# A change to a kernel

A Trainium2 kernel in raw Bass. Each change is traced through the code before it is run; then its result is given, and at the end why.

## The inputs

From the reference program:

~~~python
kernel_name = 'mk_adj_ffn_d1_adj_256_5df999'
_drawn_inputs = setup_inputs
def setup_inputs(seed: int = 0):
    np.random.seed(seed)
    _w = jnp.asarray
    def _rec_inputs():
        import jax
        import jax.numpy as jnp
        _gk = jax.random.key(seed)
        x = -0.000929 + 1 * jax.random.normal(jax.random.fold_in(_gk, 1), (8192, 256), jnp.float32)
        _a = jax.random.bernoulli(jax.random.fold_in(_gk, 2), 0.00195312, (8192, 8192))
        _a = jnp.logical_or(_a, jnp.swapaxes(_a, -1, -2))
        _a = jnp.logical_or(_a, jnp.eye(8192, dtype=bool))
        adj = _a.astype(jnp.int32)
        return x, adj
    x, adj = _rec_inputs()
    def _L0_gnn_setup():
        import jax, jax.numpy as jnp
        import numpy as np
        N = 4096
        IN_F = 256
        OUT_F = 64
        HEADS = 4
        NEG_SLOPE = 0.2
        key = jax.random.key(seed)
        k1, k2, k3, k4 = jax.random.split(key, 4)
        x = jax.random.normal(k1, (N, IN_F), dtype=jnp.float32)
        W = jax.random.normal(k2, (HEADS, IN_F, OUT_F), dtype=jnp.float32) * (1.0 / np.sqrt(IN_F))
        a = jax.random.normal(k3, (HEADS, 2 * OUT_F), dtype=jnp.float32) * (1.0 / np.sqrt(2 * OUT_F))
        adj_matrix = jax.random.randint(k4, (N, N), 0, 2, dtype=jnp.int32)
        return {'x': x, 'W': W, 'a': a, 'adj_matrix': adj_matrix}
    _L0_gnn_all = _L0_gnn_setup()
    _L0_gnn_in = {k: v for k, v in _L0_gnn_all.items() if k in ('W', 'a', )}
    del _L0_gnn_all
    def _L0_ffn_setup():
        import jax, jax.numpy as jnp
        import numpy as np
        E = 8
        K = 2
        D = 256
        H = 512
        DOUT = 256
        EPS = 1e-05
        key = jax.random.key(seed)
        ks = jax.random.split(key, 9)
        s = 0.02
        return {'x': jax.random.normal(ks[0], (4, 8192, D), jnp.float32), 'gamma': 1.0 + 0.05 * jax.random.normal(ks[1], (D,), jnp.float32), 'beta': 0.05 * jax.random.normal(ks[2], (D,), jnp.float32), 'Wr': 0.01 * jax.random.normal(ks[3], (D, E), jnp.float32), 'br': jnp.zeros((E,), jnp.float32), 'W1': s * jax.random.normal(ks[4], (E, D, H), jnp.float32), 'b1': s * jax.random.normal(ks[5], (E, H), jnp.float32), 'W2': s * jax.random.normal(ks[6], (E, H, DOUT), jnp.float32), 'b2': s * jax.random.normal(ks[7], (E, DOUT), jnp.float32)}
    _L0_ffn_all = _L0_ffn_setup()
    _L0_ffn_in = {k: v for k, v in _L0_ffn_all.items() if k in ('gamma', 'beta', 'Wr', 'br', 'W1', 'b1', 'W2', 'b2', )}
    del _L0_ffn_all
    return {
        "x": x,
        "adj": adj,
        "L0_gnn_W": _L0_gnn_in["W"],
        "L0_gnn_a": _L0_gnn_in["a"],
        "L0_ffn_gamma": _L0_ffn_in["gamma"],
        "L0_ffn_beta": _L0_ffn_in["beta"],
        "L0_ffn_Wr": _L0_ffn_in["Wr"],
        "L0_ffn_br": _L0_ffn_in["br"],
        "L0_ffn_W1": _L0_ffn_in["W1"],
        "L0_ffn_b1": _L0_ffn_in["b1"],
        "L0_ffn_W2": _L0_ffn_in["W2"],
        "L0_ffn_b2": _L0_ffn_in["b2"],
    }
def setup_inputs(seed=0):
    import zlib
    import numpy as np
    out = dict(_drawn_inputs(seed))
    spreads = {'L0_ffn_br': (0.0, 0.1)}
    factors = {'L0_ffn_gamma': 5.943, 'L0_ffn_beta': 5.066, 'L0_ffn_b1': 8.0, 'L0_ffn_b2': 4.321}
    for name, (base, spread) in spreads.items():
        noise = np.random.default_rng([zlib.crc32(name.encode()), seed]).standard_normal(out[name].shape)
        drawn = base * np.exp(spread * noise) if base else spread * noise
        out[name] = jnp.asarray(drawn.astype(out[name].dtype))
    for name, factor in factors.items():
        out[name] = (out[name] * factor).astype(out[name].dtype)
    return out
~~~

## The kernel

This version passes the check below. Parts that the changes do not touch are left out, as marked.

~~~python
from contextlib import ExitStack
import concourse.bass as bass
from concourse import mybir
F32 = mybir.dt.float32
F32R = mybir.dt.float32r
BF16 = mybir.dt.bfloat16
F16 = mybir.dt.float16
F8 = mybir.dt.float8e4
F8W = mybir.dt.float8e5
U32 = mybir.dt.uint32
ALU = mybir.AluOpType
ACT = mybir.ActivationFunctionType
AX = mybir.AxisListType.X
RMAX = bass.bass_isa.ReduceOp.max
P = 128
SLOPE = 0.2
LN_EPS = 1e-5
SHARP = 2.0 ** 80
TIE = 2.0 ** 20
HALF_TOP = 2.0 ** 14
TILES = 4
CH = TILES * P
# ... lines 23 to 26 left out
    rows = s_dram.rearrange("(u h) n -> u h n", u=1)[:, :, c * CH:(c + 1) * CH].broadcast_to([P, H, CH])
# ... lines 28 to 30 left out
    rows = adj8.rearrange("(c i) (l j) -> c l i j", i=CH, j=CH // 2)
# ... lines 32 to 36 left out
def cast_rows(pool, adj, adj8, casts, k):
# ... lines 38 to 42 left out
    pool.dma_start(to[c, m // (CASTS // 2), p0:p0 + P // (CASTS // 2)],
                   adj.rearrange("(k p q) j -> k p q j", q=2, p=P // (CASTS // 2))[k]).then_inc(casts[c % 2], 16)
def make_identity(nc, pool, ident, written):
    nc.gpsimd.memset(ident[:, :], 0.0).then_inc(written, 1)
    pool.wait_ge(written, 1)
    nc.gpsimd.affine_select(out=ident[:, :], in_=ident[:, :], compare_op=ALU.not_equal, fill=1.0,
                            base=0, pattern=[[-1, P]], channel_multiplier=1).then_inc(written, 1)
def past(c, n):
    return not isinstance(c, int) or c >= n
def turns(eng, chunks, ring, step):
    for slot in range(ring):
        step(0, slot)
# ... lines 55 to 61 stand in the diff
    RING = 4
    HO, G = H * O, 2 * H
    HALF = TILES // 2
    cE, cF, dsharp, ndst = (keep[name] for name in ("cE", "cF", "dsharp", "ndst"))
    with ExitStack() as ctx:
        def sb(name, shape, dt=F32):
            return ctx.enter_context(nc.sbuf_tensor(name, shape, dt))
        def ps(name, shape, dt=F32):
            return ctx.enter_context(nc.psum_tensor(name, shape, dt))
        def sem(name):
            return ctx.enter_context(nc.semaphore(name))
        ident = sb("p_ident", [P, P])
        ones = sb("p_ones", [P, P])
# ... lines 75 to 100 left out
        score = [sb(f"p_score{k}", [G, CH]) for k in range(2)]
        blank = sb("p_blank", [P, TILES, slots.shape[1]])
        psX = [ps(f"p_psX{k}", [P, KD, CH]) for k in range(2)]
        psS = [ps(f"p_psS{k}", [G, CH]) for k in range(2)]
# ... lines 105 to 109 left out
        s_const = sem("p_const")
# ... lines 111 to 128 left out
        s_sps = sem("p_scores_in_psum")
        s_score = sem("p_scores_ready")
# ... lines 131 to 135 left out
        s_exp = sem("p_factor_exps")
# ... lines 137 to 174 left out
        def _(sp):
# ... lines 176 to 182 left out
            def store(c):
                sp.wait_ge(s_score, c + 1)
                sp.dma_start(s_dram[:, c * CH:(c + 1) * CH], score[c % 2][0:H, :]).then_inc(s_sst[c % 2], 16)
# ... lines 186 to 191 left out
                    store(c - RING - 2)
# ... lines 193 to 199 stand in the diff
                load_src(sp, s_dram, ahead, c, H)
            sp.wait_ge(casts[0], 16 * CASTS)
            for Q in range(len(ahead["raw"])):
                load_raw(sp, adj8, ahead, Q)
            sp.wait_ge(filled, 16)
        @block.vector
        def _(dve):
            tt = nc.vector.tensor_tensor
            def fold():
                dve.wait_ge(s_w, 16 * KD)
                whole = "p k n -> p (k n)"
                tt(wsq[:, :, :].rearrange(whole), wext[:, :, :].rearrange(whole), wext[:, :, :].rearrange(whole),
                   ALU.mult).then_inc(s_sq, 1)
# ... lines 213 to 328 left out
            def root(c):
                act.wait_ge(s_aggr, c + 1)
                if c >= 2:
                    act.wait_ge(s_rstd, c - 1)
                act.sem_inc(s_carry, 1)
                nc.scalar.activation(std[c % 2][:, :], meanvar[c % 2][:, :, 1], ACT.Sqrt,
                                     bias=eps[:, 0:1]).then_inc(s_std, 1)
# ... lines 336 to 345 left out
            def turned(c):
                act.wait_ge(s_xps, c + 1)
                nc.scalar.activation(xnT(c), psX[c % 2][:, :, :], ACT.Copy).then_inc(s_xT, 1)
            def scored(c):
                act.wait_ge(s_sps, c + 1)
                if c >= 2:
                    act.wait_ge(s_sst[c % 2], 16 * (c // 2))
                    act.wait_ge(s_dps, c - 1)
                act.sem_inc(s_carry, 1)
                nc.scalar.activation(score[c % 2][:, :], psS[c % 2][:, :], ACT.Copy).then_inc(s_score, 1)
# ... lines 356 to 390 left out
        def _(pe):
            def turn(c):
                k = c % 2
                pe.wait_ge(s_xnD, c + 1)
                pe.wait_ge(s_xnA, c + 1)
                if c >= 2:
                    pe.wait_ge(s_xT, c - 1)
                pe.sem_inc(s_carry, 1)
                for t in range(TILES):
                    for kd in range(KD):
                        last = nc.tensor.transpose(psX[k][:, kd, t * P:(t + 1) * P],
                                                   xn[k][:, t, kd * P:(kd + 1) * P], ident[:, :])
                last.then_inc(s_xps, 1)
            def scores(c):
                pe.wait_ge(s_xT, c + 1)
                if c == 0:
                    pe.wait_ge(s_fold, 3 * KD)
                if c >= 2:
                    pe.wait_ge(s_score, c - 1)
                pe.sem_inc(s_carry, 1)
                for kd in range(KD):
                    last = nc.tensor.matmul(psS[c % 2][:, :], wsd[:, kd, :], xnT(c)[:, kd, :],
                                            start=(kd == 0), stop=(kd == KD - 1))
                last.then_inc(s_sps, 1)
# ... lines 415 to 435 left out
            for c in range(NC):
                turn(c)
                if c:
                    scores(c - 1)
                if c >= 2:
                    flip(c - 2)
            scores(NC - 1)
            flip(NC - 2)
# ... lines 444 to 450 stand in the diff
    COLS = QT * P
    QUADS = N // COLS
    TOTAL = NC * QUADS
    O1 = O + 1
    WIDE = 2 * O1
    TH = TILES * H
# ... lines 457 to 463 stand in the diff
    cE, cF, dsharp, ndst = (keep[name] for name in ("cE", "cF", "dsharp", "ndst"))
    with ExitStack() as ctx:
        def sb(name, shape, dt=F32):
            return ctx.enter_context(nc.sbuf_tensor(name, shape, dt))
        def sem(name):
            return ctx.enter_context(nc.semaphore(name))
# ... lines 470 to 493 left out
        s_post = sem("g_post_steps")
# ... lines 495 to 501 stand in the diff
        def by_act(Q):
# ... lines 503 to 525 left out
        def _(sp):
            def turn(Q):
                c = Q // QUADS
                if Q % QUADS == 0:
                    sp.wait_ge(casts[c % 2], 16 * CASTS * (c // 2 + 1))
                if Q >= RAWS:
                    A_ready(sp, Q - RAWS)
                load_raw(sp, adj8, ahead, Q)
            part = N // COPIES
            blanks = 1
            for Q in range(TOTAL):
                c, q = Q // QUADS, Q % QUADS
                if Q + RAWS < TOTAL:
                    turn(Q + RAWS)
# ... lines 540 to 553 stand in the diff
                pool.wait_ge(s_post, STEPS * (c + 1))
                pool.wait_ge(s_copied, 16 * COPIES)
                pool.dma_start(x1_v[c], packed.rearrange("p (b q d) -> p b q d", b=2, q=2),
                               accum_op=ALU.add).then_inc(s_out, 16)
# ... lines 558 to 699 left out
        def _(pe):
            def products(c, turn, q):
                for bank in range(NB):
# ... lines 703 to 712 left out
                    for jj in range(QT):
                        for h, lo, hi in ((LAST, 0, O1), (0, 0, WIDE), (LAST, O1, WIDE), (1, 0, WIDE), (2, 0, WIDE)):
                            rows = V[:, QT * q + jj, term, h, :, :].rearrange("p a o -> p (a o)")
                            at = WIDE * h
                            last = nc.tensor.matmul(acc[:, bank, at:at + hi - lo], mask[:, h, jj, t * P:(t + 1) * P],
                                                    rows[:, lo:hi], start=(q == 0 and jj == 0 and h == LAST and lo == 0),
                                                    stop=(q == QUADS - 1 and jj == QT - 1 and h == 2),
                                                    skip_group_check=True)
                    if q == QUADS - 1 and bank < NB - 1:
                        last.then_inc(s_bank, 1)
                last.then_inc(s_used, 1)
# ... lines 724 to 737 stand in the diff
            return ctx.enter_context(nc.sbuf_tensor(name, shape, dt))
        def sem(name):
            return ctx.enter_context(nc.semaphore(name))
        ident = sb("r_ident", [P, P])
# ... lines 742 to 748 stand in the diff
        meanvar = [sb(f"r_meanvar{k}", [P, TILES, 2]) for k in range(RING)]
        std = [sb(f"r_std{k}", [P, TILES]) for k in range(RING)]
# ... lines 751 to 789 stand in the diff
        s_gb = sem("r_gamma_beta_loaded")
        s_small = sem("r_small_loaded")
# ... lines 792 to 797 left out
        s_rstd = sem("r_rstd_ready")
# ... lines 799 to 832 stand in the diff
            make_identity(nc, pool, ident, s_id)
            nc.gpsimd.memset(eps2[:, :], LN_EPS * LN_EPS).then_inc(s_const, 1)
# ... lines 835 to 863 stand in the diff
            def root(c):
                k = c % RING
                act.wait_ge(s_aggr, c + 1)
                nc.scalar.activation(std[k][:, :], meanvar[k][:, :, 1], ACT.Sqrt, bias=eps2[:, 0:1],
                                     scale=1.0 + LN_EPS).then_inc(s_std, 1)
            def turned(c):
                k = c % 2
                act.wait_ge(s_xps, c + 1)
# ... lines 872 to 891 stand in the diff
            def measure(c):
# ... lines 893 to 902 left out
            def normalise(c):
                k = c % RING
                dve.wait_ge(s_std, c + 1)
                nc.vector.reciprocal(rstd[k][:, :], std[k][:, :]).then_inc(s_rstd, 1)
                dve.wait_ge(s_rstd, c + 1)
                for t in range(TILES):
# ... lines 909 to 978 stand in the diff
                k = c % 2
                pe.wait_ge(s_nrm, c + 1)
                if c >= 2:
                    pe.wait_ge(s_xT, c - 1)
                for t in range(TILES):
                    for kd in range(KD):
# ... lines 985 to 1019 stand in the diff
        def sb(name, shape, dt=F32):
            return ctx.enter_context(nc.sbuf_tensor(name, shape, dt))
        def sem(name):
            return ctx.enter_context(nc.semaphore(name))
# ... lines 1024 to 1030 stand in the diff
        w1l = [sb(f"e_w1l{k}", [P, KD, HID], F32R) for k in range(2)]
# ... lines 1032 to 1035 left out
        rows = [sb(f"e_rows{k}", [P, TILES, W]) for k in range(RING)]
        xT = [sb(f"e_xT{k}", [P, KD, CH]) for k in range(2)]
# ... lines 1038 to 1048 left out
        s_own = sem("e_table_loaded")
        s_colps = sem("e_cols_in_psum")
        s_cols = sem("e_cols_ready")
        s_rows = [sem(f"e_rows_loaded{k}") for k in range(RING)]
# ... lines 1053 to 1072 left out
        slots_v = slots.rearrange("(c t p) f -> c p t f", p=P, t=TILES)
        block = ctx.enter_context(nc.Block())
        @block.sync
        def _(sp):
# ... lines 1077 to 1088 stand in the diff
                if t:
                    sp.wait_ge(s_w1l, t)
                sp.dma_start(w1raw.rearrange("p (k n) -> p k n", k=KD),
                             w1[bass.ds(e, 1), :, :].rearrange("u (k p) n -> p (u k) n", p=P)).then_inc(s_w1, 16)
                if t:
                    sp.wait_ge(s_w2l, t)
                sp.dma_start(w2raw.rearrange("p (k n) -> p k n", k=M),
                             w2[bass.ds(e, 1), :, :].rearrange("u (k p) n -> p (u k) n", p=P)).then_inc(s_w2, 16)
# ... lines 1097 to 1134 left out
            def turned(t):
                k = t % 2
                act.wait_ge(s_xps, t + 1)
                if t >= 2:
                    act.wait_ge(s_xl, t - 1)
                for kd in range(KD):
                    last = copy(xT[k][:, kd, :], psX[:, kd, :], ACT.Identity, bias=cols[:, KD + kd:KD + kd + 1],
                                scale=cols[:, kd:kd + 1])
                last.then_inc(s_xT, 1)
# ... lines 1144 to 1224 left out
        def _(pe):
            def turn(t):
                pe.wait_ge(s_rows[t % RING], 16 * (t // RING) + 16)
                if t:
                    pe.wait_ge(s_xT, t)
                for j in range(TILES):
                    for kd in range(KD):
                        last = nc.tensor.transpose(psX[:, kd, j * P:(j + 1) * P],
                                                   rows[t % RING][:, j, kd * P:(kd + 1) * P], ident[:, :])
                last.then_inc(s_xps, 1)
# ... lines 1235 to 1269 left out
            for n in range(M * NS):
# ... lines 1271 to 1274 left out
                second(n)
def layer(nc, x, adj, gnn_w, gnn_a, gamma, beta, wr, br, w1, b1, w2, b2, out):
    N, D = x.shape
    H, _, O = gnn_w.shape
    NE = w1.shape[0]
    NT = N // P
# ... lines 1281 to 1288 stand in the diff
        casts = [graph.enter_context(nc.semaphore(f"adj_rows_cast{k}")) for k in range(2)]
        filled = graph.enter_context(nc.semaphore("slots_blanked"))
        V_flat = sb("V", [P, NT * 2 * H * 2 * (O + 1)], F16)
        V = V_flat[:, :].rearrange("p (n f h a o) -> p n f h a o", n=NT, f=2, h=H, a=2)
        keep = {name: sb(name, [P, NT, H]) for name in ("cE", "cF", "dsharp")}
        keep["ndst"] = sb("ndst", [P, NT])
        keep["V_flat"] = V_flat
        ahead = {"raw": [sb(f"raw{k}", [P, 2, CH, 2], F8W) for k in range(3)],
# ... lines 1297 to 1306 stand in the diff
    import numpy as _np
# ... lines 1308 to 1320 left out
~~~

## The check

Each version is built for the chip and then run in the instruction-level simulator with its race detector on. The run must end, and the outputs must be finite and agree with the reference within bounds. A version can fail by a data race, a semaphore race, a deadlock, NaN or inf, wrong values, a read of memory that it has not written, or a refusal by the build. The simulator fills memory that was never written with NaN and refuses most reads of bytes that still belong to an earlier tile.

## Change 1, to the kernel above

~~~diff
--- before.py
+++ after.py
@@ -55,7 +55,7 @@
     with eng.Fori(1, chunks // ring) as i:
         for slot in range(ring):
             step(i, slot)
-def project(nc, x, adj, adj8, casts, gnn_w, gnn_a, s_dram, slots, filled, V, keep, ahead):
+def project(nc, x, adj, adj8, casts, gnn_w, gnn_a, s_dram, slots, filled, spare, V, keep, ahead):
     N, D = x.shape
     H, _, O = gnn_w.shape
     NT, NC, KD = N // P, N // CH, D // P
@@ -193,7 +193,7 @@
             for c in range(NC - RING - 2, NC):
                 store(c)
             sp.wait_ge(s_blank, 2)
-            sp.dma_start(slots[0:CH, :].rearrange("(t p) f -> p t f", p=P), blank[:, :, :]).then_inc(filled, 16)
+            sp.dma_start(slots[spare:spare + CH, :].rearrange("(t p) f -> p t f", p=P), blank[:, :, :]).then_inc(filled, 16)
             for k in range(2):
                 sp.wait_ge(s_sst[k], 16 * (NC // 2))
             for c in range(2):
@@ -444,7 +444,7 @@
             flip(NC - 1)
             for c in range(NC):
                 products(c)
-def attend(nc, x, adj, adj8, casts, filled, s_dram, x1_dram, slots, V, keep, ahead, H, O):
+def attend(nc, x, adj, adj8, casts, filled, s_dram, x1_dram, slots, spare, V, keep, ahead, H, O):
     N = adj.shape[0]
     NT, NC = N // P, N // CH
     QT = 4
@@ -457,7 +457,7 @@
     NG = 2 * TH
     NB = 2 * TILES
     LAST = H - 1
-    SLOT_TILES = slots.shape[0] // CH
+    BLANKS = (slots.shape[0] - spare) // CH
     RAWS, SETS, PAIR = 3, 3, 2
     DENS = 5
     STEPS = 3
@@ -495,7 +495,7 @@
         s_out = sem("g_x1_added")
         s_carry = sem("g_wait_carrier")
         x1_v = token_rows(x1_dram[0:N, :])
-        slots_v = slots.rearrange("(c a r) f -> c a (r f)", a=16, r=CH // 16)
+        slots_v = slots[spare:, :].rearrange("(c a r) f -> c a (r f)", a=16, r=CH // 16)
         sums_v = sums[:, :, :].rearrange("p (n t h) o -> p h n t o", h=H, n=2)
         packed = bass.AP(sums[:, 0, 0:1].tensor, sums[:, 0, 0:1].offset,
                          [list(sums[:, 0, 0:1].ap[0]), [1, TH * O]])
@@ -540,14 +540,14 @@
                 if Q % 2 == 1 and Q // 2 < COPIES:
                     at = slice(Q // 2 * part, (Q // 2 + 1) * part)
                     sp.dma_start(x1_dram[at, :], x[at, :]).then_inc(s_copied, 16)
-                if Q % 6 == 5 and blanks < SLOT_TILES:
+                if Q % 6 == 5 and blanks < BLANKS:
                     sp.dma_start(slots_v[blanks], slots_v[0]).then_inc(filled, 16)
                     blanks += 1
                 if q == QUADS - 1 and c + 2 < NC:
                     sp.wait_ge(s_step, QUADS * (c + 1))
                     sp.wait_ge(s_cmp, QUADS * (c + 1))
                     load_src(sp, s_dram, ahead, c + 2, H)
-            sp.wait_ge(filled, 16 * SLOT_TILES)
+            sp.wait_ge(filled, 16 * BLANKS)
         @block.gpsimd
         def _(pool):
             def add(c):
@@ -724,14 +724,17 @@
             for c in range(NC):
                 for q in range(QUADS):
                     products(c, c, q)
-def route(nc, x1_dram, slots, table, gamma, beta, wr, br, N):
+def route(nc, x1_dram, slots, table, gamma, beta, wr, br, N, NS):
     D = x1_dram.shape[1]
     NE = wr.shape[1]
     NT, NC, KD = N // P, N // CH, D // P
-    SLOT_TILES = slots.shape[0] // CH
-    STEPS_E = N // CH
+    REGION = N // CH + 1
     W = slots.shape[1]
     RING = 4
+    GROUP = 2
+    GT = GROUP * TILES
+    NG = NC // GROUP
+    SEATS = 2 * NE
     BIG = 1e30
     with ExitStack() as ctx:
         def sb(name, shape, dt=F32):
@@ -742,7 +745,7 @@
         gb = sb("r_gamma_beta", [2 * KD, P])
         cols = sb("r_cols", [P, 2 * KD])
         wrs = sb("r_wr", [P, KD, NE])
-        brow = sb("r_br", [P, NE])
+        bcol = sb("r_br", [NE, 1])
         eps2 = sb("r_eps2", [P, 1])
         xs = [sb(f"r_xs{k}", [P, TILES, D]) for k in range(RING)]
         stats = [sb(f"r_stats{k}", [P, TILES, 6]) for k in range(RING)]
@@ -751,39 +754,41 @@
         rstd = [sb(f"r_rstd{k}", [P, TILES]) for k in range(RING)]
         rows = sb("r_rows", [P, NT, W])
         xT = [sb(f"r_xT{k}", [P, KD, CH]) for k in range(2)]
-        logits = sb("r_logits", [P, NT, NE])
-        rest = sb("r_rest", [P, NT, NE])
-        tmp = sb("r_tmp", [P, NT, NE])
-        first = sb("r_first", [P, NT, NE])
-        second = sb("r_second", [P, NT, NE])
-        both = sb("r_both", [P, NT, NE])
-        best = sb("r_best", [P, 2, NT])
-        rank = sb("r_rank", [P, 2, NT])
-        gap = sb("r_gap", [P, NT])
-        onep = sb("r_onep", [P, NT])
-        wtop = sb("r_wtop", [P, 2, NT])
+        score = [sb(f"r_score{k}", [NE, CH]) for k in range(2)]
+        tmp = sb("r_tmp", [P, GT, NE])
+        first = [sb(f"r_first{k}", [P, GT, NE]) for k in range(2)]
+        rest = sb("r_rest", [P, GT, NE])
+        second = [sb(f"r_second{k}", [P, GT, NE]) for k in range(2)]
+        both = [sb(f"r_both{k}", [P, GT, NE], BF16) for k in range(2)]
+        best = sb("r_best", [P, 2, GT])
+        rank = sb("r_rank", [P, 2, GT])
+        gap = [sb(f"r_gap{k}", [P, GT]) for k in range(3)]
         rev = sb("r_rev", [P, NE])
-        carry = sb("r_carry", [P, NE, NT])
-        upto = sb("r_upto", [P, NE, NT])
-        place = sb("r_place", [P, NT, NE])
-        tri = sb("r_tri", [P, P])
-        ones = sb("r_ones", [P, P])
-        levels = sb("r_levels", [P, STEPS_E])
-        over = sb("r_over", [P, NE, STEPS_E])
+        tri = sb("r_tri", [P, P], BF16)
+        ones = sb("r_ones", [P, P], BF16)
+        start0 = sb("r_region_starts", [P, NE])
+        place = [sb(f"r_place{k}", [P, GT + 1, NE]) for k in range(2)]
+        slot_f = sb("r_slot_f", [P, 2, GT])
+        slot = sb("r_slot", [P, 2, NT], U32)
         count = sb("r_count", [P, NE])
-        ends = sb("r_ends", [P, NE])
-        base = sb("r_base", [P, NE])
-        tiles = sb("r_tiles", [P, SLOT_TILES])
-        past_end = sb("r_past_end", [P, SLOT_TILES, NE])
-        owner = sb("r_owner", [P, SLOT_TILES])
-        owner_i = sb("r_owner_i", [P, SLOT_TILES], U32)
-        totals = sb("r_totals", [P, NE, NT])
-        slot_f = sb("r_slot_f", [P, 2, NT])
-        slot = sb("r_slot", [P, 2, NT], U32)
+        levels = sb("r_levels", [P, REGION - 1])
+        over = sb("r_over", [P, NE, REGION - 1])
+        sizes = sb("r_sizes", [P, SEATS])
+        homes = sb("r_homes", [P, SEATS + 1])
+        ends = sb("r_ends", [P, SEATS])
+        moves = sb("r_moves", [P, SEATS])
+        hops = sb("r_hops", [P, SEATS])
+        unit = sb("r_unit", [P, SEATS])
+        tiles = sb("r_tiles", [P, NS])
+        past_end = sb("r_past_end", [P, NS, SEATS])
+        picked = sb("r_picked", [P, NS, SEATS])
+        found = sb("r_found", [P, 2, NS])
+        table_i = sb("r_table", [P, 2, NS], U32)
+        fill_i = sb("r_fill", [P, NE], U32)
         psX = [ctx.enter_context(nc.psum_tensor(f"r_psX{k}", [P, KD, CH], F32)) for k in range(2)]
+        psS = ctx.enter_context(nc.psum_tensor("r_psS", [NE, CH], F32))
         psL = ctx.enter_context(nc.psum_tensor("r_psL", [P, NT, NE], F32))
-        psW = ctx.enter_context(nc.psum_tensor("r_psW", [P, NT, NE], F32))
-        psT = ctx.enter_context(nc.psum_tensor("r_psT", [P, NT, NE], F32))
+        psW = ctx.enter_context(nc.psum_tensor("r_psW", [P, GT + 1, NE], F32))
         psC = ctx.enter_context(nc.psum_tensor("r_psC", [P, 2 * KD], F32))
         s_id = sem("r_identity")
         s_const = sem("r_const")
@@ -799,34 +804,48 @@
         s_nrm = sem("r_rows_ready")
         s_xps = sem("r_xT_in_psum")
         s_xT = sem("r_xT_ready")
+        s_sps = sem("r_scores_in_psum")
+        s_score = sem("r_scores_ready")
         s_lg = sem("r_logits_in_psum")
         s_v = sem("r_vector_steps")
         s_gap = sem("r_gap_ready")
-        s_exp = sem("r_exp_ready")
         s_both = sem("r_picks_ready")
         s_pos = sem("r_positions_in_psum")
+        s_placed = sem("r_places_ready")
         s_slot = sem("r_slots_ready")
-        s_gate = sem("r_gate_written")
-        s_owner = sem("r_owner_ready")
+        s_gate1 = sem("r_first_gates")
+        s_gate2 = sem("r_second_gates")
+        s_table = sem("r_table_ready")
+        s_fill = sem("r_fill_starts_ready")
+        s_filled = sem("r_tails_blanked")
         s_tab = sem("r_table_stored")
         s_sc1 = sem("r_first_scattered")
         s_sc2 = sem("r_second_scattered")
         s_carry = sem("r_wait_carrier")
         x1_v = x1_dram[0:N, :].rearrange("(c t p) d -> c p t d", p=P, t=TILES)
+        blank = slots[NE * REGION * CH:(NE * REGION + 1) * CH, :].rearrange("(a r) f -> a (r f)", a=16)
         block = ctx.enter_context(nc.Block())
+        def of(g):
+            return slice(GT * g, GT * (g + 1))
         @block.sync
         def _(sp):
             sp.dma_start(xs[0][:, :, :], x1_v[0]).then_inc(s_x[0], 16)
             sp.dma_start(gb[0:KD, :], gamma.rearrange("(k p) -> k p", p=P)).then_inc(s_gb, 16)
             sp.dma_start(gb[KD:2 * KD, :], beta.rearrange("(k p) -> k p", p=P)).then_inc(s_gb, 16)
             sp.dma_start(wrs[:, :, :], wr.rearrange("(k p) e -> p k e", p=P)).then_inc(s_small, 16)
-            sp.dma_start(brow[:, :], br.rearrange("(u e) -> u e", u=1).broadcast_to([P, NE])).then_inc(s_small, 16)
+            sp.dma_start(bcol[:, :], br.rearrange("(e u) -> e u", u=1)).then_inc(s_small, 16)
             for c in range(1, NC):
                 if c >= RING:
                     sp.wait_ge(s_nrm, c - RING + 1)
                 sp.dma_start(xs[c % RING][:, :, :], x1_v[c]).then_inc(s_x[c % RING], 16)
-            sp.wait_ge(s_owner, 1)
-            sp.dma_start(table, owner_i[0:1, :]).then_inc(s_tab, 16)
+            sp.wait_ge(s_fill, 1)
+            for e in range(NE):
+                at = sp.value_load(fill_i[0:1, e:e + 1], min_val=0, max_val=NE * REGION * CH - CH)
+                sp.dma_start(slots[bass.ds(at, CH), :].rearrange("(a r) f -> a (r f)", a=16),
+                             blank).then_inc(s_filled, 16)
+            sp.wait_ge(s_table, 2)
+            sp.dma_start(table, table_i[0:1, :, :].rearrange("p a n -> p (a n)")).then_inc(s_tab, 16)
+            sp.wait_ge(s_filled, 16 * NE)
             sp.wait_ge(s_tab, 16)
         @block.gpsimd
         def _(pool):
@@ -835,29 +854,42 @@
             nc.gpsimd.memset(ones[:, :], 1.0).then_inc(s_const, 1)
             nc.gpsimd.iota(rev[:, :], pattern=[[-1, NE]], base=NE, channel_multiplier=0,
                            allow_small_or_imprecise_dtypes=True).then_inc(s_const, 1)
-            nc.gpsimd.iota(levels[:, :], pattern=[[CH, STEPS_E]], base=0, channel_multiplier=0,
+            nc.gpsimd.iota(start0[:, :], pattern=[[REGION * CH, NE]], base=0, channel_multiplier=0,
                            allow_small_or_imprecise_dtypes=True).then_inc(s_const, 1)
-            nc.gpsimd.iota(tiles[:, :], pattern=[[1, SLOT_TILES]], base=0, channel_multiplier=0,
+            nc.gpsimd.iota(levels[:, :], pattern=[[CH, REGION - 1]], base=CH, channel_multiplier=0,
                            allow_small_or_imprecise_dtypes=True).then_inc(s_const, 1)
-            nc.gpsimd.memset(carry[:, :, :], 1.0).then_inc(s_const, 1)
-            pool.wait_ge(s_const, 6)
-            nc.gpsimd.memset(carry[:, :, 0:1], 0.0).then_inc(s_const, 1)
+            nc.gpsimd.iota(tiles[:, :], pattern=[[1, NS]], base=0, channel_multiplier=0,
+                           allow_small_or_imprecise_dtypes=True).then_inc(s_const, 1)
+            nc.gpsimd.iota(homes[:, 0:SEATS], pattern=[[0, 2], [REGION, NE]], base=0, channel_multiplier=0,
+                           allow_small_or_imprecise_dtypes=True).then_inc(s_const, 1)
+            nc.gpsimd.memset(homes[:, SEATS:SEATS + 1], float(NE * REGION)).then_inc(s_const, 1)
+            nc.gpsimd.memset(sizes[:, :], 1.0).then_inc(s_const, 1)
+            nc.gpsimd.memset(unit[:, :], 1.0).then_inc(s_const, 1)
+            nc.gpsimd.memset(hops[:, :], 1.0).then_inc(s_const, 1)
+            nc.gpsimd.iota(rows[:, :, D].bitcast(U32), pattern=[[P, NT]], base=0,
+                           channel_multiplier=1).then_inc(s_const, 1)
+            pool.wait_ge(s_const, 12)
+            nc.gpsimd.memset(hops[:, NE - 1:NE], float(1 - NE)).then_inc(s_const, 1)
             nc.gpsimd.affine_select(out=tri[:, :], in_=ones[:, :], compare_op=ALU.is_gt, fill=0.0, base=0,
                                     pattern=[[1, P]], channel_multiplier=-1).then_inc(s_const, 1)
-            nc.gpsimd.iota(rows[:, :, D].bitcast(U32), pattern=[[P, NT]], base=0,
-                           channel_multiplier=1).then_inc(s_const, 1)
-            pool.wait_ge(s_const, 9)
-            pool.wait_ge(s_nrm, NC)
-            pool.wait_ge(s_slot, 1)
-            pool.wait_ge(s_gate, 1)
-            for t in range(NT):
-                nc.gpsimd.indirect_dma_start(out=slots, out_offset=bass.IndirectOffsetOnAxis(slot[:, 0, t:t + 1], 0),
-                                             in_=rows[:, t, :], in_offset=None).then_inc(s_sc1, 16)
-            pool.wait_ge(s_slot, 2)
-            pool.wait_ge(s_gate, 2)
-            for t in range(NT):
-                nc.gpsimd.indirect_dma_start(out=slots, out_offset=bass.IndirectOffsetOnAxis(slot[:, 1, t:t + 1], 0),
-                                             in_=rows[:, t, :], in_offset=None).then_inc(s_sc2, 16)
+            pool.wait_ge(s_const, 14)
+            def scatter(g, k, landed):
+                for t in range(GT * g, GT * (g + 1)):
+                    nc.gpsimd.indirect_dma_start(out=slots,
+                                                 out_offset=bass.IndirectOffsetOnAxis(slot[:, k, t:t + 1], 0),
+                                                 in_=rows[:, t, :], in_offset=None).then_inc(landed, 16)
+            for g in range(NG):
+                pool.wait_ge(s_nrm, GROUP * (g + 1))
+                pool.wait_ge(s_slot, 2 * g + 1)
+                pool.wait_ge(s_gate1, g + 1)
+                scatter(g, 0, s_sc1)
+                if g:
+                    pool.wait_ge(s_slot, 2 * g)
+                    pool.wait_ge(s_gate2, g)
+                    scatter(g - 1, 1, s_sc2)
+            pool.wait_ge(s_slot, 2 * NG)
+            pool.wait_ge(s_gate2, NG)
+            scatter(NG - 1, 1, s_sc2)
             pool.wait_ge(s_sc2, 16 * NT)
         @block.scalar
         def _(act):
@@ -872,20 +904,43 @@
                 if c == 0:
                     act.wait_ge(s_cols, 1)
                 if c >= 2:
-                    act.wait_ge(s_lg, c - 1)
+                    act.wait_ge(s_sps, c - 1)
                 for kd in range(KD):
                     last = nc.scalar.activation(xT[k][:, kd, :], psX[k][:, kd, :], ACT.Identity,
                                                 bias=cols[:, KD + kd:KD + kd + 1], scale=cols[:, kd:kd + 1])
                 last.then_inc(s_xT, 1)
+            def scored(c):
+                k = c % 2
+                act.wait_ge(s_sps, c + 1)
+                if c == 0:
+                    act.wait_ge(s_small, 32)
+                if c >= 2:
+                    act.wait_ge(s_lg, c - 1)
+                nc.scalar.activation(score[k][:, :], psS[:, :], ACT.Identity, bias=bcol[:, 0:1],
+                                     scale=1.0).then_inc(s_score, 1)
+            def first_gates(g):
+                act.wait_ge(s_gap, g + 1)
+                if g == 0:
+                    act.wait_ge(s_const, 14)
+                nc.scalar.activation(rows[:, of(g), D + 1], gap[g % 3][:, :], ACT.Sigmoid).then_inc(s_gate1, 1)
+            def second_gates(g):
+                act.wait_ge(s_sc1, 16 * GT * (g + 1))
+                nc.scalar.activation(rows[:, of(g), D + 1], gap[g % 3][:, :], ACT.Sigmoid,
+                                     scale=-1.0).then_inc(s_gate2, 1)
             act.wait_ge(s_const, 1)
-            for c in range(NC):
-                root(c)
-                if c >= 2:
-                    turned(c - 2)
-            turned(NC - 2)
-            turned(NC - 1)
-            act.wait_ge(s_gap, 1)
-            nc.scalar.activation(gap[:, :], gap[:, :], ACT.Exp).then_inc(s_exp, 1)
+            for i in range(NC + 2):
+                if i < NC:
+                    root(i)
+                if i >= 2:
+                    turned(i - 2)
+                    scored(i - 2)
+                if i >= 2 * GROUP + 1 and i % GROUP == 1:
+                    first_gates((i - 2 * GROUP - 1) // GROUP)
+                if i >= 3 * GROUP + 1 and i % GROUP == 1:
+                    second_gates((i - 3 * GROUP - 1) // GROUP)
+            first_gates(NG - 1)
+            for g in range(NG - 2, NG):
+                second_gates(g)
         @block.vector
         def _(dve):
             tt, ts, stt = nc.vector.tensor_tensor, nc.vector.tensor_scalar, nc.vector.scalar_tensor_tensor
@@ -909,70 +964,83 @@
                     last = ts(rows[:, TILES * c + t, 0:D], xs[k][:, t, :], meanvar[k][:, t, 0:1],
                               rstd[k][:, t:t + 1], ALU.subtract, ALU.mult)
                 last.then_inc(s_nrm, 1)
+            steps = 0
+            def done(instruction):
+                nonlocal steps
+                steps += 1
+                instruction.then_inc(s_v, 1)
+                dve.wait_ge(s_v, steps)
+            three = [P, GT, NE]
+            def per_expert(row):
+                return row.unsqueeze(1).broadcast_to(three)
+            def per_token(col):
+                return col.unsqueeze(2).broadcast_to(three)
+            def pick(scores, k, chosen):
+                done(nc.vector.tensor_reduce(best[:, k, :], scores, AX, ALU.max))
+                done(tt(tmp[:, :, :], scores, per_token(best[:, k, :]), ALU.is_equal))
+                done(tt(tmp[:, :, :], tmp[:, :, :], per_expert(rev[:, :]), ALU.mult))
+                done(nc.vector.tensor_reduce(rank[:, k, :], tmp[:, :, :], AX, ALU.max))
+                done(tt(chosen, per_token(rank[:, k, :]), per_expert(rev[:, :]), ALU.is_equal))
+            def choose(g):
+                one, two = first[g % 2][:, :, :], second[g % 2][:, :, :]
+                logits = psL[:, of(g), :]
+                dve.wait_ge(s_lg, GROUP * (g + 1))
+                if g == 0:
+                    dve.wait_ge(s_const, 14)
+                pick(logits, 0, one)
+                done(stt(out=rest[:, :, :], in0=one, scalar=-BIG, in1=logits, op0=ALU.mult, op1=ALU.add))
+                pick(rest[:, :, :], 1, two)
+                if g >= 2:
+                    dve.wait_ge(s_pos, g - 1)
+                tt(both[g % 2][:, :, :], one, two, ALU.add).then_inc(s_both, 1)
+                if g >= 3:
+                    dve.wait_ge(s_gate2, g - 2)
+                tt(gap[g % 3][:, :], best[:, 0, :], best[:, 1, :], ALU.subtract).then_inc(s_gap, 1)
+            def locate(g):
+                run = start0[:, :] if g == 0 else place[(g - 1) % 2][:, GT, :]
+                at = place[g % 2]
+                dve.wait_ge(s_pos, g + 1)
+                tt(at[:, :, :], psW[:, :, :], run.unsqueeze(1).broadcast_to([P, GT + 1, NE]),
+                   ALU.add).then_inc(s_placed, 1)
+                dve.wait_ge(s_placed, g + 1)
+                for k, chosen in enumerate((first, second)):
+                    done(tt(rest[:, :, :], chosen[g % 2][:, :, :], at[:, 0:GT, :], ALU.mult))
+                    done(nc.vector.tensor_reduce(slot_f[:, k, :], rest[:, :, :], AX, ALU.add))
+                    nc.vector.tensor_copy(slot[:, k, of(g)], slot_f[:, k, :]).then_inc(s_slot, 1)
+                    dve.wait_ge(s_slot, 2 * g + k + 1)
             dve.wait_ge(s_colps, 1)
             nc.vector.tensor_copy(cols[:, :], psC[:, :]).then_inc(s_cols, 1)
             for c in range(NC):
                 measure(c)
                 if c:
                     normalise(c - 1)
+                if c >= 2 * GROUP and c % GROUP == 0:
+                    choose((c - 2 * GROUP) // GROUP)
+                if c >= 2 * GROUP and c % GROUP == 1:
+                    locate((c - 2 * GROUP) // GROUP)
             normalise(NC - 1)
-            steps = 0
-            def done(instruction):
-                nonlocal steps
-                steps += 1
-                instruction.then_inc(s_v, 1)
-                dve.wait_ge(s_v, steps)
-            three = [P, NT, NE]
-            def per_expert(row):
-                return row.unsqueeze(1).broadcast_to(three)
-            def per_token(col):
-                return col.unsqueeze(2).broadcast_to(three)
-            def pick(scores, k, chosen):
-                done(nc.vector.tensor_reduce(best[:, k, :], scores[:, :, :], AX, ALU.max))
-                done(tt(tmp[:, :, :], scores[:, :, :], per_token(best[:, k, :]), ALU.is_equal))
-                done(tt(tmp[:, :, :], tmp[:, :, :], per_expert(rev[:, :]), ALU.mult))
-                done(nc.vector.tensor_reduce(rank[:, k, :], tmp[:, :, :], AX, ALU.max))
-                done(tt(chosen[:, :, :], per_token(rank[:, k, :]), per_expert(rev[:, :]), ALU.is_equal))
-            dve.wait_ge(s_small, 32)
-            dve.wait_ge(s_const, 9)
-            dve.wait_ge(s_lg, NC)
-            done(tt(logits[:, :, :], psL[:, :, :], per_expert(brow[:, :]), ALU.add))
-            pick(logits, 0, first)
-            done(stt(out=rest[:, :, :], in0=first[:, :, :], scalar=-BIG, in1=logits[:, :, :],
-                     op0=ALU.mult, op1=ALU.add))
-            pick(rest, 1, second)
-            tt(gap[:, :], best[:, 1, :], best[:, 0, :], ALU.subtract).then_inc(s_gap, 1)
-            tt(both[:, :, :], first[:, :, :], second[:, :, :], ALU.add).then_inc(s_both, 1)
-            dve.wait_ge(s_exp, 1)
-            done(ts(onep[:, :], gap[:, :], 1.0, None, ALU.add))
-            done(nc.vector.reciprocal(wtop[:, 0, :], onep[:, :]))
-            done(tt(wtop[:, 1, :], gap[:, :], wtop[:, 0, :], ALU.mult))
-            nc.vector.tensor_copy(rows[:, :, D + 1], wtop[:, 0, :]).then_inc(s_gate, 1)
-            dve.wait_ge(s_pos, 1)
-            done(nc.vector.tensor_copy(totals[:, :, :], psT[:, :, :].rearrange("p t e -> p e t")))
-            done(nc.vector.tensor_tensor_scan(upto[:, :, :].rearrange("p e t -> p (e t)"),
-                                              carry[:, :, :].rearrange("p e t -> p (e t)"),
-                                              totals[:, :, :].rearrange("p e t -> p (e t)"), 0.0, ALU.mult, ALU.add))
-            done(tt(over[:, :, :], upto[:, :, NT - 1:NT].broadcast_to([P, NE, STEPS_E]),
-                    levels[:, :].unsqueeze(1).broadcast_to([P, NE, STEPS_E]), ALU.is_gt))
-            done(nc.vector.tensor_reduce(count[:, :], over[:, :, :], AX, ALU.add))
-            done(nc.vector.tensor_tensor_scan(ends[:, :], ones[:, 0:NE], count[:, :], 0.0, ALU.mult, ALU.add))
-            done(tt(base[:, :], ends[:, :], count[:, :], ALU.subtract))
-            done(ts(base[:, :], base[:, :], float(CH), None, ALU.mult))
-            done(tt(place[:, :, :], upto[:, :, :].rearrange("p e t -> p t e"),
-                    totals[:, :, :].rearrange("p e t -> p t e"), ALU.subtract))
-            done(tt(place[:, :, :], place[:, :, :], psW[:, :, :], ALU.add))
-            done(tt(place[:, :, :], place[:, :, :], per_expert(base[:, :]), ALU.add))
-            for k, chosen in enumerate((first, second)):
-                done(tt(rest[:, :, :], chosen[:, :, :], place[:, :, :], ALU.mult))
-                done(nc.vector.tensor_reduce(slot_f[:, k, :], rest[:, :, :], AX, ALU.add))
-                nc.vector.tensor_copy(slot[:, k, :], slot_f[:, k, :]).then_inc(s_slot, 1)
-            done(tt(past_end[:, :, :], tiles[:, :].unsqueeze(2).broadcast_to([P, SLOT_TILES, NE]),
-                    ends[:, :].unsqueeze(1).broadcast_to([P, SLOT_TILES, NE]), ALU.is_ge))
-            done(nc.vector.tensor_reduce(owner[:, :], past_end[:, :, :], AX, ALU.add))
-            ts(owner_i[:, :], owner[:, :], float(NE - 1), None, ALU.min).then_inc(s_owner, 1)
-            dve.wait_ge(s_sc1, 16 * NT)
-            nc.vector.tensor_copy(rows[:, :, D + 1], wtop[:, 1, :]).then_inc(s_gate, 1)
+            for g in range(NG - 2, NG):
+                choose(g)
+                locate(g)
+            upto = place[(NG - 1) % 2][:, GT, :]
+            nc.vector.tensor_copy(fill_i[:, :], upto).then_inc(s_fill, 1)
+            done(tt(count[:, :], upto, start0[:, :], ALU.subtract))
+            done(tt(over[:, :, :], count[:, :].unsqueeze(2).broadcast_to([P, NE, REGION - 1]),
+                    levels[:, :].unsqueeze(1).broadcast_to([P, NE, REGION - 1]), ALU.is_ge))
+            done(nc.vector.tensor_reduce(sizes[:, 0:NE], over[:, :, :], AX, ALU.add))
+            done(tt(homes[:, NE:SEATS], homes[:, NE:SEATS], sizes[:, 0:NE], ALU.add))
+            done(nc.vector.tensor_tensor_scan(ends[:, :], unit[:, :], sizes[:, :], 0.0, ALU.mult, ALU.add))
+            done(tt(moves[:, :], homes[:, 1:SEATS + 1], homes[:, 0:SEATS], ALU.subtract))
+            done(tt(moves[:, :], moves[:, :], sizes[:, :], ALU.subtract))
+            all_seats = [P, NS, SEATS]
+            done(tt(past_end[:, :, :], tiles[:, :].unsqueeze(2).broadcast_to(all_seats),
+                    ends[:, :].unsqueeze(1).broadcast_to(all_seats), ALU.is_ge))
+            for k, change in enumerate((hops, moves)):
+                done(tt(picked[:, :, :], past_end[:, :, :], change[:, :].unsqueeze(1).broadcast_to(all_seats),
+                        ALU.mult))
+                done(nc.vector.tensor_reduce(found[:, k, :], picked[:, :, :], AX, ALU.add))
+            ts(table_i[:, 0, :], found[:, 0, :], float(NE - 1), None, ALU.min).then_inc(s_table, 1)
+            tt(table_i[:, 1, :], found[:, 1, :], tiles[:, :], ALU.add).then_inc(s_table, 1)
         @block.tensor
         def _(pe):
             def turn(c):
@@ -985,35 +1053,57 @@
                         last = nc.tensor.transpose(psX[k][:, kd, t * P:(t + 1) * P],
                                                    rows[:, TILES * c + t, kd * P:(kd + 1) * P], ident[:, :])
                 last.then_inc(s_xps, 1)
-            def score(c):
+            def scores(c):
                 k = c % 2
                 pe.wait_ge(s_xT, c + 1)
+                if c:
+                    pe.wait_ge(s_score, c)
+                for kd in range(KD):
+                    last = nc.tensor.matmul(psS[:, :], wrs[:, kd, :], xT[k][:, kd, :], start=(kd == 0),
+                                            stop=(kd == KD - 1))
+                last.then_inc(s_sps, 1)
+            def logits(c):
+                pe.wait_ge(s_score, c + 1)
                 for t in range(TILES):
-                    for kd in range(KD):
-                        last = nc.tensor.matmul(psL[:, TILES * c + t, :], xT[k][:, kd, t * P:(t + 1) * P],
-                                                wrs[:, kd, :], start=(kd == 0), stop=(kd == KD - 1))
+                    last = nc.tensor.transpose(psL[:, TILES * c + t, :], score[c % 2][:, t * P:(t + 1) * P],
+                                               ident[0:NE, 0:NE])
                 last.then_inc(s_lg, 1)
+            def positions(g):
+                pe.wait_ge(s_both, g + 1)
+                if g:
+                    pe.wait_ge(s_placed, g)
+                chosen = both[g % 2]
+                nc.tensor.matmul(psW[:, 0:GT, :].rearrange("p t e -> p (t e)"), tri[:, :],
+                                 chosen[:, :, :].rearrange("p t e -> p (t e)"), start=True, stop=False,
+                                 skip_group_check=True)
+                for t in range(GT):
+                    last = nc.tensor.matmul(psW[:, t + 1:GT + 1, :], ones[:, :],
+                                            chosen[:, t:t + 1, :].broadcast_to([P, GT - t, NE]), start=False,
+                                            stop=(t == GT - 1), skip_group_check=True)
+                last.then_inc(s_pos, 1)
             pe.wait_ge(s_id, 2)
             pe.wait_ge(s_gb, 32)
             nc.tensor.transpose(psC[:, :], gb[:, :], ident[0:2 * KD, 0:2 * KD]).then_inc(s_colps, 1)
             pe.wait_ge(s_small, 32)
-            for c in range(NC):
-                turn(c)
-                if c:
-                    score(c - 1)
-            score(NC - 1)
-            pe.wait_ge(s_const, 9)
-            pe.wait_ge(s_both, 1)
-            every = both[:, :, :].rearrange("p t e -> p (t e)")
-            nc.tensor.matmul(psW[:, :, :].rearrange("p t e -> p (t e)"), tri[:, :], every, start=True, stop=True)
-            nc.tensor.matmul(psT[:, :, :].rearrange("p t e -> p (t e)"), ones[:, :], every,
-                             start=True, stop=True).then_inc(s_pos, 1)
-def experts(nc, slots, table, gamma, beta, w1, b1, w2, b2, out):
+            pe.wait_ge(s_const, 14)
+            for i in range(NC):
+                if i >= 2 * GROUP + 1 and i % GROUP == 1:
+                    positions((i - 2 * GROUP - 1) // GROUP)
+                if i >= 2:
+                    logits(i - 2)
+                turn(i)
+                if i:
+                    scores(i - 1)
+            logits(NC - 2)
+            scores(NC - 1)
+            logits(NC - 1)
+            for g in range(NG - 2, NG):
+                positions(g)
+def experts(nc, slots, table, NS, gamma, beta, w1, b1, w2, b2, out):
     N, DO = out.shape
     NE, D, HID = w1.shape
     W = slots.shape[1]
     KD, M = D // P, HID // P
-    NS = slots.shape[0] // CH
     RING = 4
     AHEAD = 2
     with ExitStack() as ctx:
@@ -1024,7 +1114,7 @@
         ident = sb("e_ident", [P, P])
         gb = sb("e_gamma_beta", [2 * KD, P])
         cols = sb("e_cols", [P, 2 * KD])
-        owner = sb("e_owner", [1, NS], U32)
+        owner = sb("e_owner", [1, 2 * NS], U32)
         w1raw = sb("e_w1raw", [P, KD * HID])
         w2raw = sb("e_w2raw", [P, M * DO])
         w1h = [sb(f"e_w1h{k}", [P, KD, HID], F32R) for k in range(2)]
@@ -1077,12 +1167,14 @@
             def load_rows(t):
                 if t >= RING:
                     sp.wait_ge(s_add[t % 2], 16 * TILES * ((t - RING) // 2 + 1))
-                sp.dma_start(rows[t % RING][:, :, :], slots_v[t]).then_inc(s_rows[t % RING], 16)
+                at = sp.value_load(owner[0:1, NS + t:NS + t + 1], min_val=0, max_val=slots.shape[0] // CH - 1)
+                sp.dma_start(rows[t % RING][:, :, :],
+                             slots_v[bass.ds(at, 1)].rearrange("u p t f -> p (u t) f")).then_inc(s_rows[t % RING], 16)
             sp.dma_start(owner[:, :], table).then_inc(s_own, 16)
             sp.dma_start(gb[0:KD, :], gamma.rearrange("(k p) -> k p", p=P)).then_inc(s_gb, 16)
             sp.dma_start(gb[KD:2 * KD, :], beta.rearrange("(k p) -> k p", p=P)).then_inc(s_gb, 16)
+            sp.wait_ge(s_own, 16)
             load_rows(0)
-            sp.wait_ge(s_own, 16)
             for t in range(NS):
                 k = t % 2
                 e = sp.value_load(owner[0:1, t:t + 1], min_val=0, max_val=NE - 1)
@@ -1281,8 +1373,9 @@
     NS = 2 * N // CH + NE - 1
     s_dram = nc.dram_tensor("src_scratch", [H, N], F32, kind="Internal").ap()
     adj8 = nc.dram_tensor("adj_scratch", [N, N // 2], BF16, kind="Internal").ap()
-    slots = nc.dram_tensor("slot_scratch", [NS * CH, D + 2], F32, kind="Internal").ap()
-    table = nc.dram_tensor("owner_scratch", [1, NS], U32, kind="Internal").ap()
+    spare = NE * (N + CH)
+    slots = nc.dram_tensor("slot_scratch", [spare + (NE - 1) * CH, D + 2], F32, kind="Internal").ap()
+    table = nc.dram_tensor("owner_scratch", [1, 2 * NS], U32, kind="Internal").ap()
     with ExitStack() as graph:
         def sb(name, shape, dt=F32):
             return graph.enter_context(nc.sbuf_tensor(name, shape, dt))
@@ -1297,10 +1390,10 @@
                  "src": [sb(f"src{k}", [P, H, CH]) for k in range(2)],
                  "raw_turned": [graph.enter_context(nc.semaphore(f"raw_turned{k}")) for k in range(3)],
                  "src_loaded": [graph.enter_context(nc.semaphore(f"src_loaded{k}")) for k in range(2)]}
-        project(nc, x, adj, adj8, casts, gnn_w, gnn_a, s_dram, slots, filled, V, keep, ahead)
-        attend(nc, x, adj, adj8, casts, filled, s_dram, out, slots, V, keep, ahead, H, O)
-    route(nc, out, slots, table, gamma, beta, wr, br, N)
-    experts(nc, slots, table, gamma, beta, w1, b1, w2, b2, out)
+        project(nc, x, adj, adj8, casts, gnn_w, gnn_a, s_dram, slots, filled, spare, V, keep, ahead)
+        attend(nc, x, adj, adj8, casts, filled, s_dram, out, slots, spare, V, keep, ahead, H, O)
+    route(nc, out, slots, table, gamma, beta, wr, br, N, NS)
+    experts(nc, slots, table, NS, gamma, beta, w1, b1, w2, b2, out)
 _INS = ["x", "adj", "L0_gnn_W", "L0_gnn_a", "L0_ffn_gamma", "L0_ffn_beta", "L0_ffn_Wr", "L0_ffn_br",
         "L0_ffn_W1", "L0_ffn_b1", "L0_ffn_W2", "L0_ffn_b2"]
 def kernel(**inputs):
~~~

### Trace

1. Hunks in order.
 - `project`: gains `spare`; the blank tile goes to `slots[spare:spare + CH]`, incrementing `filled`.
 - `attend`: `BLANKS` replaces `SLOT_TILES`; `slots_v` starts at `spare`.
 - `route` tensors: groups of GROUP=2 chunks; `score`, `first`, `second`, `both`, `gap` and `place` are rings; new `psS`; `psW` is [P, 9, 8]; `psT` is gone.
 - `route` SP: `bcol` load, eight tail-blanking DMAs, a two-row table.
 - `route` Pool: new constants, scatters per group.
 - `route` ACT: `scored`, `first_gates`, `second_gates`.
 - `route` DVE: `choose`, `locate`, table arithmetic.
 - `route` PE: `scores`, `logits` by transpose, `positions`.
 - `experts`: `owner` is [1, 2*NS]; `load_rows` uses a loaded address.
 - `layer`: new sizes of `slots` and `table`.

2. Sizes. N=8192, CH=512, NC=16, NE=8, NS=39. REGION=17, so the regions end at 8*17*512=69632, and `spare = NE * (N + CH)` is also 69632. `slots` has 73216 rows, or 143 tiles. BLANKS=7; `project` writes the first, `attend` issues 1 to 6, and `sp.wait_ge(filled, 16 * BLANKS)` wants 112 = 7*16. The counts agree.

3. Constants. The increments are eps2 1, ones 2, rev 3, start0 4, levels 5, tiles 6, homes 7, homes end 8, sizes 9, unit 10, hops 11, row ids 12. `pool.wait_ge(s_const, 12)` precedes the `hops` overwrite (13) and `tri` (14). Consumers wait for 14. Can `act.wait_ge(s_const, 1)` see anything but eps2? eps2 is the first increment, as before. The two-dimensional iota pattern on `homes[:, 0:SEATS]` covers 2*8=16 elements; the count matches, and the Trainium skill does not say whether the ranks must match.

4. Table arithmetic. `levels` is 512 to 8192, so `sizes[0:8]` is floor(count/512) and each tail seat is 1. Counts sum to 16384. If every remainder is zero there are 40 seats' tiles, and the 40th is an all-blank tail, so 39 suffice. Otherwise floors sum to at most 31, giving 39. The minimum is 25+8=33, leaving 6 spare tiles at 136 to 141, below 143. Hops run 0..7, then -7 returns to 0, then up; past the last seat 8 is clamped to 7. `moves` telescopes to homes[s]-ends[s-1]. The values are right.

5. Tail blanking. `at` is `upto`, at most 60928+8192=69120, equal to `max_val`. Does a blank write touch a scattered row? Scatters go below `upto` of each region and the blank goes from `upto` to `upto+512`, inside the region since 8192+512=8704. The rows are disjoint. The blank rows' contents are in left-out lines.

6. `psW`. The `tri` matmul with `start=True` writes columns 0..63. For t=0 the `ones` matmul covers tiles 1..8: 1..7 accumulate, and tile 8 has clear bits (the start clears the whole bank), so it is overwritten and later matmuls add. Exclusive prefixes and the group total result. bf16 holds 0 and 1 exactly. Reuse is guarded by `pe.wait_ge(s_placed, g)`. PSUM takes 4 banks for `psX`, one each for `psS` and `psL`, plus `psW` and `psC`: it fits. `psC` was copied by DVE before the first `s_both`, so sharing a bank would be ordered.

7. `psS` and `score`. `scores(c)` waits `s_score >= c`, so the single bank has been read. `scored(c)` waits `s_lg >= c-1` before rewriting `score[c%2]`, meaning logits(c-2) has finished. `turned(c)` waits `s_sps >= c-1`. All closed. `bcol` has a wait of 32 covering both small loads.

8. `psL` is one bank of 2 KiB. Does PE write it while DVE reads it? DVE at c=4 runs `choose(0)` after normalise(3), with `dve.wait_ge(s_lg, 2)`; it reads `psL[:, 0:8]` in the reduce, the compare and the `stt`. PE at i=4 runs logits(2), which needs `s_score >= 3`; scores(2) runs at i=3 after turn(3), which needs `s_nrm >= 4`. Nothing there waits for `choose(0)`; `positions(0)`, with its `s_both` wait, stands at i=5, after logits(2). The columns differ, but the PSUM page of the Trainium skill says to guard by bank and quadrant, not by address. This is a possible bank conflict. PE has turn(3) and scores(2) to run first, so an actual overlap in time is less certain than the missing order.

9. Rings of `choose` and `locate`. `gap[g%3]` waits `s_gate2 >= g-2`, so second_gates(g-3) is done. `both[g%2]` waits `s_pos >= g-1`. `first` and `second` are read by `locate(g-2)` earlier on the same queue, behind `done` waits. These close.

10. Scatter semaphore. Each first scatter of a group is 8 DMAs on `s_sc1`, 128 per group. `second_gates(g)` has `act.wait_ge(s_sc1, 16 * GT * (g + 1))` and then overwrites `rows[:, of(g), D + 1]`, which the group's first scatters read. Can scatters of group g+1 contribute to that count? Take g=0. ACT at i=7 runs `first_gates(1)`, raising `s_gate1` to 2, then `second_gates(0)` waiting for 128. Pool at g=1 waits `s_nrm >= 4`, `s_slot >= 3`, `s_gate1 >= 2`, and issues `scatter(1, 0, s_sc1)`. None of these waits covers completion of `scatter(0, 0)`. Sixteen DMAs may be in flight on `s_sc1` while ACT waits for 128.

11. Middle trip, g=3. The wait is for 512. Pool at g=4 has passed `s_gate2 >= 3` at the end of its trip g=3, which implies `s_sc1 >= 384` only. Group 4's increments can therefore fill in for unfinished group 3 ones. Last trip, g=7: 1024 is the total, so it is safe; g=6 waits 896 after `first_gates(7)` has released group 7, so it is exposed.

12. Does queue order save it? The DMA page of the Trainium skill says completion is per engine, and two in-flight DMAs sharing a semaphore can satisfy an intermediate wait early. Elsewhere the code splits such streams, as in `s_x[c % RING]` and `s_sst[c % 2]`; the old route waited only for the whole total, `16 * NT`. This intermediate wait is new and can be met by different increments. `s_sc2` is waited only at its total.

13. `experts`. `sp.wait_ge(s_own, 16)` now precedes `load_rows(0)`, the table's first reader. `at` is at most 142. Closed.

14. Weighing. The arithmetic and addresses hold. Two order faults remain: the intermediate waits on `s_sc1`, present for groups 0 to 6 whatever the timing, and the same-bank overlap in `psL`, which depends on overlap in time or on bank-wise tracking. The forecast is a semaphore race at `second_gates`, with the `psL` bank conflict as the second candidate.

Verdict before the run: it fails with a semaphore race (chance of passing: 27 in 100).

### Result

The version failed with a data race.

~~~text
PsumBankConflict: PSUM bank conflict (core 0): PE WRITE(r_psL) and the earlier DVE READ(r_psL) both use PSUM bank 5, partitions 0-31, and nothing orders them: the earlier instruction is DVE instruction #2380 and engine PE is only synchronized with DVE instructions through #2374.
Prior Instruction I-54540 : DVE TensorScalarPtr wait:S[r_vector_steps]>=5 out=[dt.float32@r_rest_set:[[64, 128], [1, 64]]] in=[dt.float32@r_first0_set:[[64, 128], [1, 64]], -1000000000000000000000000000000, dt.float32@r_psL_set:[[512, 128], [1, 64]]] op0=AluOpType.mult reverse0=False op1=AluOpType.add reverse1=False apply_transpose=False is_tensor_scalar_addr=False is_scalar_tensor_tensor=True is_tensor_tensor_scan=False negate_second_output=False  update:S[r_vector_steps]++1
Current Instruction I-55159 :  PE Matmult wait:S[r_scores_ready]>=3 out=[dt.float32@r_psL_set+64:[[512, 128], [1, 8]]] in=[dt.float32@r_ident_set:[[128, 8], [1, 8]], dt.float32@r_score0_set:[[512, 8], [1, 128]]] start_tensor_calc=True stop_tensor_calc=True is_transpose=True tile_size=(32, 128) tile_position=(0, 0) 
~~~

## Trying a fix

Step 8 found it: PE's transpose writes `r_psL+64`, bank 5, after `r_scores_ready>=3`, while DVE #2380, the `stt` of `choose(0)`, reads that bank; PE is synchronized only through #2374. `logits` must wait for `choose`. Steps 10 and 11's `s_sc1` race is mended too, by parity.

~~~diff
--- before.py
+++ after.py
@@ -820,5 +820,5 @@
         s_filled = sem("r_tails_blanked")
         s_tab = sem("r_table_stored")
-        s_sc1 = sem("r_first_scattered")
+        s_sc1 = [sem(f"r_first_scattered{k}") for k in range(2)]
         s_sc2 = sem("r_second_scattered")
         s_carry = sem("r_wait_carrier")
@@ -883,5 +883,5 @@
                 pool.wait_ge(s_slot, 2 * g + 1)
                 pool.wait_ge(s_gate1, g + 1)
-                scatter(g, 0, s_sc1)
+                scatter(g, 0, s_sc1[g % 2])
                 if g:
                     pool.wait_ge(s_slot, 2 * g)
@@ -925,5 +925,5 @@
                 nc.scalar.activation(rows[:, of(g), D + 1], gap[g % 3][:, :], ACT.Sigmoid).then_inc(s_gate1, 1)
             def second_gates(g):
-                act.wait_ge(s_sc1, 16 * GT * (g + 1))
+                act.wait_ge(s_sc1[g % 2], 16 * GT * (g // 2 + 1))
                 nc.scalar.activation(rows[:, of(g), D + 1], gap[g % 3][:, :], ACT.Sigmoid,
                                      scale=-1.0).then_inc(s_gate2, 1)
@@ -1065,4 +1065,6 @@
             def logits(c):
                 pe.wait_ge(s_score, c + 1)
+                if c and c % GROUP == 0:
+                    pe.wait_ge(s_both, c // GROUP)
                 for t in range(TILES):
                     last = nc.tensor.transpose(psL[:, TILES * c + t, :], score[c % 2][:, t * P:(t + 1) * P],
~~~

`s_both` follows every `psL` read of `choose(g)`, and `choose(g)` needs only `logits(2g+1)`, so the new wait before `logits(2g+2)` closes no cycle. Group g+2 reuses a scatter semaphore only after Pool has seen `s_gate2 >= g+1`, which follows the wait in `second_gates(g)`. One semaphore is added and no PSUM. The remaining risk is a hidden fault, such as the detector's view of dynamic tail blanks beside the indirect scatters. Chance of passing: 77 in 100.

The patched version passed the check.

The pass confirms that `s_both`, raised after the last `psL` read of `choose(g)`, supplies the missing order, though also after the second `pick`. PE gives up running `logits(2g+2)` beside `choose(g)`; `turn(2g+4)` already came later, since its `s_nrm >= 2g+5` is raised by `normalise(2g+4)`, which DVE runs after `choose(g)`. "`choose(g)` needs only `logits(2g+1)`" is too narrow: it also waits for `s_pos` from g=2, met by earlier `positions`, and from g=3, after raising `s_both`, for `s_gate2`, met by `second_gates(g-3)`. Both belong to earlier groups, so no cycle closes. The `s_sc1` hunks were not tested alone; the patched version was not run on a chip.

## Why change 1 failed

The Trainium skill's PSUM page has two engines kept apart by bank and quadrant; disjoint columns of `psL` do not help. Before the change `dve.wait_ge(s_lg, NC)` held every read until PE had written all logits.

A chip is exposed too: if the accesses coincide, that page gives `PSUM_COLLISION` and wrong read data.

The trace in hindsight. Step 8 found the pair, then discounted it: "so an actual overlap in time is less certain than the missing order". The missing order was itself the fault. Step 14 made the bank conflict depend "on overlap in time or on bank-wise tracking" and ranked it second.

The printed loops gave the order of meeting. The conflict arises at PE's i=4 against DVE's c=4. The `s_sc1` hazard needs group 1's scatters and ACT's i=7, so it comes later.

Steps 10 to 12 hold by the code and the DMA page: group g+1's increments are ordered neither after the wait in `second_gates(g)` nor after the increments that it counts. The failing run stopped before it could report that.

To carry over. When a change lets ScalarE or VectorE read finished columns of a PSUM bank while PE still writes other columns of it, look for an order in both directions per bank and quadrant, by a wait or a chain of waits. Treat a missing order as a fault whatever the expected timing, and rank it by loop trip.
